# A change to a kernel

A Trainium2 kernel in raw Bass. Each change is traced through the code before it is run; then its result is given, and at the end why.

## The inputs

From the reference program:

~~~python
kernel_name = 'mk_adj_preln_d2_adj_r2_7664bc'
_drawn_inputs = setup_inputs
def setup_inputs(seed: int=0):
    np.random.seed(seed)
    _w = jnp.asarray
    def _rec_inputs():
        import jax
        import jax.numpy as jnp
        _gk = jax.random.key(seed)
        x = 7.22e-05 + 1 * jax.random.normal(jax.random.fold_in(_gk, 1), (2048, 512), jnp.float32)
        _a = jax.random.bernoulli(jax.random.fold_in(_gk, 2), 0.0078125, (2048, 2048))
        _a = jnp.logical_or(_a, jnp.swapaxes(_a, -1, -2))
        _a = jnp.logical_or(_a, jnp.eye(2048, dtype=bool))
        _af = _a.astype(jnp.float32)
        _af = _af * jax.random.uniform(jax.random.fold_in(_gk, 3), (2048, 2048), jnp.float32, 0.05, 1)
        adj = _af
        return (x, adj)
    x, adj = _rec_inputs()
    def _L0_gnn_setup():
        import jax, jax.numpy as jnp
        import numpy as np
        N = 4096
        IN_FEATURES = 512
        OUT_FEATURES = 512
        key = jax.random.key(seed)
        k_x, k_adj, k_w, k_b = jax.random.split(key, 4)
        x = jax.random.normal(k_x, (N, IN_FEATURES), dtype=jnp.float32)
        adj = jax.random.uniform(k_adj, (N, N), dtype=jnp.float32)
        stdv = 1.0 / np.sqrt(OUT_FEATURES)
        weight = jax.random.uniform(k_w, (IN_FEATURES, OUT_FEATURES), dtype=jnp.float32, minval=-stdv, maxval=stdv)
        bias = jax.random.uniform(k_b, (OUT_FEATURES,), dtype=jnp.float32, minval=-stdv, maxval=stdv)
        return {'x': x, 'adj': adj, 'weight': weight, 'bias': bias}
    _L0_gnn_all = _L0_gnn_setup()
    _L0_gnn_in = {k: v for k, v in _L0_gnn_all.items() if k in ('weight', 'bias')}
    del _L0_gnn_all
    def _L1_gnn_setup():
        import jax, jax.numpy as jnp
        import numpy as np
        N = 4096
        D = 512
        def adjacent_mat(adj):
            adj = adj + jnp.eye(adj.shape[0], dtype=adj.dtype)
            deg = jnp.sum(adj, axis=1)
            dinv = jnp.where(deg > 0, deg ** (-0.5), 0.0).astype(adj.dtype)
            return dinv[:, None] * adj * dinv[None, :]
        key = jax.random.key(seed)
        k1, k2 = jax.random.split(key)
        x = jax.random.normal(k1, (N, D), dtype=jnp.float32)
        Coefficient2 = 1e-08 * jnp.ones((N, N), dtype=jnp.float32)
        A = jax.random.uniform(k2, (N, N), dtype=jnp.float32)
        return {'x': x, 'Coefficient2': Coefficient2, 'A': A}
    _L1_gnn_all = _L1_gnn_setup()
    _L1_gnn_in = {k: v for k, v in _L1_gnn_all.items() if k in ()}
    del _L1_gnn_all
    return {'x': x, 'adj': adj, 'L0_gnn_weight': _L0_gnn_in['weight'], 'L0_gnn_bias': _L0_gnn_in['bias']}
def setup_inputs(seed=0):
    import zlib
    import numpy as np
    out = dict(_drawn_inputs(seed))
    spreads = {}
    factors = {'L0_gnn_bias': 8.0}
    for name, (base, spread) in spreads.items():
        noise = np.random.default_rng([zlib.crc32(name.encode()), seed]).standard_normal(out[name].shape)
        drawn = base * np.exp(spread * noise) if base else spread * noise
        out[name] = jnp.asarray(drawn.astype(out[name].dtype))
    for name, factor in factors.items():
        out[name] = (out[name] * factor).astype(out[name].dtype)
    return out
~~~

## The kernel

This version passes the check below. Parts that the changes do not touch are left out, as marked.

~~~python
import concourse.bass as bass
from concourse import mybir
from contextlib import ExitStack
def two_layer_graph_conv(nc, x, adj, weight, bias, adj_t_blocks, out):
    fp32 = mybir.dt.float32
    fp32r = mybir.dt.float32r
    ALU = mybir.AluOpType
    ACT = mybir.ActivationFunctionType
    P = 128
    B = 32
    G = P // B
    N, D = x.shape
    NT = N // P
    ND = D // P
    W = N // G
    H = NT // 2
    S = 4
    EPS = 1e-5
    WARM_UP = 7
    FILL = 3
    HEAD_BLOCKS = 10
    SPLIT2, SPLIT3 = NT, NT + 2 * NT
    TILE2, TILE3 = NT, 2 * NT
    x_rows = x.rearrange("(q t a) d -> q a t d", q=G, a=B)
    out_rows = out.rearrange("(q t a) d -> q a t d", q=G, a=B)
    adj_src = adj.rearrange("(c t b) (q j) -> q t b c j", c=G, b=B, q=G)
    adj_half = adj.rearrange("(r k a) (q h m) -> h r k a q m", r=G, a=B, q=G, h=2)
    kept_half = adj_t_blocks.rearrange("(h t) p (k m) -> h k p t m", h=2, m=P)
    ctx = ExitStack()
    with ctx:
        def sb(name, shape, dt=fp32):
            return ctx.enter_context(nc.sbuf_tensor(name, shape, dt))
        def sem(name):
            return ctx.enter_context(nc.semaphore(name))
        act_hi = sb("act_hi", [P, NT, D], fp32r)
        act_lo = sb("act_lo", [P, NT, D], fp32r)
        nxt = sb("nxt", [P, NT, D])
        res = sb("res", [P, NT, D])
        X_GROUPS = ((0, 1), (1, 2), (2, 3), (3, 4), (4, 6), (6, 8), (8, 12), (12, 16))
        RSTD_GROUPS = ((0, 2), (2, 4), (4, 8), (8, 12), (12, 16))
        blk_hi = sb("blk_hi", [P, 2, N], fp32r)
        blk_lo = sb("blk_lo", [P, 2, N], fp32r)
        nat = sb("nat", [P, 2, N])
        tr = sb("tr", [P, 2, N])
        hT_hi = sb("hT_hi", [P, 2, D], fp32r)
        hT_lo = sb("hT_lo", [P, 2, D], fp32r)
        ident = sb("ident", [P, P])
        ident2 = sb("ident2", [P, P])
        same_row = sb("same_row", [P, G, P])
        row_part = sb("row_part", [P, NT, G])
        col_part = sb("col_part", [P, 2, NT])
        col_sum = sb("col_sum", [P, NT])
        dinv = sb("dinv", [P, NT])
        half_dinv = sb("half_dinv", [P, NT])
        deg = sb("deg", [P, NT])
        deg_pos = sb("deg_pos", [P, NT])
        stats = sb("stats", [P, 6])
        mv = sb("mv", [P, NT, 2])
        neg_mean = sb("neg_mean", [P, NT])
        rt = sb("rt", [P, 5, 2 * NT])
        rstd = rt[:, 4, 0:NT]
        g_scale = sb("g_scale", [P, NT])
        acc = ctx.enter_context(nc.psum_tensor("acc", [P, 8, D], fp32))
        HT, FIRST, SUM, JUNK = 2, 2, 4, (4, 5, 6, 7)
        SUP = (0, 1, 4, 5)
        w_raw, w_hi, w_lo = nat[:, 1, :], blk_hi[:, 1, :], blk_lo[:, 1, :]
        def unit(t, s):
            return t[:, s // 2, (s % 2) * (N // 2):(s % 2 + 1) * (N // 2)]
        s_x = [sem(f"s_x_in{j}") for j in range(len(X_GROUPS))]
        s_w = [sem(f"s_w_loaded{c}") for c in range(ND)]
        s_ident = sem("s_ident")
        s_same = sem("s_same_row")
        s_whi = sem("s_w_hi")
        s_wlo = sem("s_w_lo")
        s_xb = [sem(f"s_x_plus_bias{j}") for j in range(4)]
        s_var = sem("s_var_ready")
        s_root = sem("s_root_ready")
        s_mean = sem("s_neg_mean")
# ... lines 79 to 99 left out
        s_sym = sem("s_sym")
        s_hi_head = sem("s_blk_hi_head")
        s_lo_head = sem("s_blk_lo_head")
        s_bhi = sem("s_blk_hi")
        s_blo = sem("s_blk_lo")
        s_used = sem("s_act_used")
        s_unit = sem("s_unit_done")
        s_acc = sem("s_acc_done")
        s_x1 = sem("s_x1")
        s_h1 = sem("s_h1")
        s_z = sem("s_z")
        s_o = sem("s_o")
        s_dvar = sem("s_deg_ready")
        s_droot = sem("s_deg_root")
        s_ch = sem("s_dve_chain")
        s_out = sem("s_out")
        block = ctx.enter_context(nc.Block())
        @block.sync
        def _(sp):
            def group(q):
                return slice(B * q, B * (q + 1))
            def load_x(j, quarters=range(G)):
                t0, t1 = X_GROUPS[j]
                for q in quarters:
                    sp.dma_start(res[group(q), t0:t1, :], x_rows[q, :, t0:t1, :]).then_inc(s_x[j], 16)
            def load_src(t, par):
                for q in range(G):
                    sp.dma_start(nat[group(q), par, :].rearrange("b (c j) -> b c j", c=G), adj_src[q, t, :, :, :])\
                      .then_inc(s_nat[par], 16)
            load_x(0, (0, 1))
            load_x(1, (0, 1))
            for c in range(ND):
                sp.dma_start(w_raw[:, c * D:(c + 1) * D], weight[c * P:(c + 1) * P, :]).then_inc(s_w[c], 16)
            for j in range(2, len(X_GROUPS)):
                load_x(j)
            load_src(0, 0)
            sp.wait_ge(s_wlo, ND)
            load_src(1, 1)
            def keep(t, par):
                sp.wait_ge(s_trn, t + 1)
                sp.dma_start(adj_t_blocks[t, :, :], tr[:, par, :]).then_inc(s_keep[par], 16)
            def layer1(t, par):
                keep(t, par)
                sp.wait_ge(s_rsum, t + 1)
                load_src(t + 2, par)
            with sp.Fori(0, NT // 2 - 1) as i:
# ... lines 146 to 148 left out
            keep(NT - 1, 1)
            def load_unit(half, k, s):
                for q in range(G):
                    sp.dma_start(unit(nat, s)[group(q), :].rearrange("a (q m) -> a q m", q=G),
                                 adj_half[half, q, k, :, :, :]).then_inc(s_natu[s], 16)
                sp.dma_start(unit(tr, s).rearrange("p (t m) -> p t m", m=P), kept_half[half, k, :, :, :])\
                  .then_inc(s_tru[s], 16)
            for s in range(S):
                par = s // 2
                sp.wait_ge(s_rsum, NT - 1 + par)
                sp.wait_ge(s_keep[par], 16 * (NT // 2))
                sp.wait_ge(s_keep[1], 16 * (H // 2))
                sp.wait_ge(s_blo, NT - 1 + par)
                load_unit(0, s, s)
            def reload_unit(half, k, s):
                sp.wait_ge(s_sym, NT * half + k - S + 1)
                sp.nop(nofuse=True)
                sp.wait_ge(s_blo, SPLIT2 + NT * half + k - S + 1)
                load_unit(half, k, s)
            with sp.Fori(1, NT // S) as i:
                for s in range(S):
                    reload_unit(0, S * i + s, s)
            with sp.Fori(0, NT // S) as i:
                for s in range(S):
                    reload_unit(1, S * i + s, s)
            def load_kept(v, par):
                sp.dma_start(tr[:, par, :], adj_t_blocks[v, :, :]).then_inc(s_tr[par], 16)
            sp.wait_ge(s_blo, SPLIT3 - 2)
            load_kept(0, 0)
            sp.wait_ge(s_blo, SPLIT3)
            load_kept(1, 1)
            def reload_kept(v, par):
                sp.wait_ge(s_blo, SPLIT3 + v - 1)
                load_kept(v, par)
            def store(v, quarters=range(G)):
                sp.wait_ge(s_o, v + 1)
                for q in quarters:
                    sp.dma_start(out_rows[q, :, v, :], res[group(q), v, :]).then_inc(s_out, 16)
            reload_kept(2, 0)
            with sp.Fori(0, NT // 2 - 2) as i:
                reload_kept(2 * i + 3, 1)
                store(2 * i)
                reload_kept(2 * i + 4, 0)
                store(2 * i + 1)
            reload_kept(NT - 1, 1)
            with sp.Fori(NT - 4, NT - 1) as v:
                store(v)
            store(NT - 1, (0, 1))
            sp.wait_ge(s_out, 16 * G * NT)
        @block.gpsimd
        def _(pool):
            nc.gpsimd.memset(ident[:, :], 0.0).then_inc(s_ident, 1)
            nc.gpsimd.memset(ident2[:, :], 0.0).then_inc(s_ident, 1)
            pool.wait_ge(s_ident, 2)
            for m, v in ((ident, 1.0), (ident2, 2.0)):
                nc.gpsimd.affine_select(out=m[:, :], in_=m[:, :], compare_op=ALU.not_equal, fill=v,
                                        base=0, pattern=[[-1, P]], channel_multiplier=1).then_inc(s_ident, 1)
            def add_bias(t0, n):
                for t in range(t0, t0 + n):
                    pool.dma_start(res[:, t, :], bias.rearrange("(a n) -> a n", a=1).broadcast_to([P, D]),
                                   accum_op=ALU.add).then_inc(s_xb[t // 4], 16)
            for t in range(0, NT, 4):
                pool.wait_ge(s_h, t + 4)
                add_bias(t, 4)
            nc.gpsimd.memset(col_sum[:, :], 0.0).then_inc(s_cinit, 1)
            nc.gpsimd.memset(same_row[:, :, :], 0.0).then_inc(s_same, 1)
            pool.wait_ge(s_same, 1)
            for c in range(G):
                for q in range(G):
                    part = same_row[:, c, B * c:B * (c + 1)]
                    nc.gpsimd.affine_select(out=part, in_=part, compare_op=ALU.not_equal, fill=1.0, base=-B * q,
                                            pattern=[[-1, B]], channel_multiplier=1).then_inc(s_same, 1)
                    pool.wait_ge(s_same, 2 + G * c + q)
            def add_cols(t, par):
                pool.wait_ge(s_bhi, t + 1)
                nc.gpsimd.tensor_tensor(col_sum[:, :], col_sum[:, :], col_part[:, par, :], ALU.add)\
                  .then_inc(s_csum, 1)
                pool.wait_ge(s_csum, t + 1)
            pool.wait_ge(s_cinit, 1)
            with pool.Fori(0, NT // 2) as i:
                add_cols(2 * i, 0)
                add_cols(2 * i + 1, 1)
        @block.tensor
        def _(pe):
            def product(dst, w, a, first, last):
                nc.tensor.matmul(dst, w[0], a[0], start=first, stop=False)
                nc.tensor.matmul(dst, w[0], a[1], start=False, stop=False)
                return nc.tensor.matmul(dst, w[1], a[0], start=False, stop=last)
            def transpose_h(t, par, reused=True):
                pe.wait_ge(s_h, t + 1)
                if reused:
                    pe.wait_ge(s_hTlo, t - 1)
                for c in range(ND):
                    ins = nc.tensor.transpose(acc[:, HT + par, c * P:(c + 1) * P],
                                              nxt[:, par, c * P:(c + 1) * P], ident[:, :])
                ins.then_inc(s_hT, 1)
            def support(t, slot, reused=True, between=None):
                par = slot % 2
                pe.wait_ge(s_hThi, t + 1)
# ... lines 248 to 250 left out
                for c in range(ND):
# ... lines 252 to 254 left out
                    ins = product(acc[:, SUP[slot], :], (hT_hi[:, par, k], hT_lo[:, par, k]),
                                  (w_hi[:, n], w_lo[:, n]), c == 0, c == ND - 1)
                ins.then_inc(s_sup, 1)
            def first_pass(t, h, w, chunks, ready=None):
                for c in chunks:
                    if ready is not None:
                        pe.wait_ge(ready, c + 1)
                    ins = nc.tensor.matmul(acc[:, SUP[t], :], h[:, t, c * P:(c + 1) * P], w[:, c * D:(c + 1) * D],
                                           start=c == 0 and h is hT_hi and w is w_hi,
                                           stop=c == ND - 1 and w is w_lo)
                return ins
# ... lines 266 to 286 left out
            def act_tile(k):
                return act_hi[:, k, :], act_lo[:, k, :]
            def aggregate(split, bank, par, fresh=None, release=False, head=False):
                if head:
                    pe.wait_ge(s_lo_head, 1)
                else:
                    pe.wait_ge(s_bhi, split)
                    pe.wait_ge(s_blo, split)
                for k in range(NT):
                    if head and k == HEAD_BLOCKS:
                        pe.wait_ge(s_bhi, split)
                        pe.wait_ge(s_blo, split)
                    if fresh is not None:
                        pe.wait_ge(s_ahi, fresh + k + 1)
                        pe.wait_ge(s_alo, fresh + k + 1)
                    m = slice(k * P, (k + 1) * P)
                    ins = product(acc[:, bank, :], (blk_hi[:, par, m], blk_lo[:, par, m]), act_tile(k),
                                  k == 0, k == NT - 1)
                    if release and k < NT - 1:
                        ins.then_inc(s_used, 1)
                ins.then_inc(s_acc, 1)
            pe.wait_ge(s_ident, 4)
            def idle_products(n):
                for _ in range(n):
                    nc.tensor.matmul(acc[:, SUM, 0:P], ident[:, :], ident[:, :], start=True, stop=True)
# ... lines 312 to 327 left out
            def layer1(t, par):
                pe.wait_ge(s_x1, t - 1)
                aggregate(t + 1, par, par)
# ... lines 331 to 336 left out
            for c in range(G):
                ins = nc.tensor.matmul(acc[:, SUM, 0:NT], same_row[:, c, :], row_part[:, :, c],
                                       start=c == 0, stop=c == G - 1)
            ins.then_inc(s_rtot, 1)
            pe.wait_ge(s_x1, NT - 2)
            aggregate(NT, 1, 1, release=True)
            def unit_products(half, k, s, bank_free=None, done=None):
                u = NT * half + k
                pe.wait_ge(s_bhi, SPLIT2 + u + 1)
                pe.wait_ge(s_blo, SPLIT2 + u + 1)
                if half == 0:
                    pe.wait_ge(s_ahi, NT + k + 1)
                    pe.wait_ge(s_alo, NT + k + 1)
                for i in range(H):
# ... lines 351 to 355 left out
                    if done is not None:
                        ins.then_inc(done, 1)
                if done is None:
                    ins.then_inc(s_unit, 1)
            def free_first(i):
                if (FIRST + i) % 8 == SUM:
                    pe.wait_ge(s_dvar, 1)
                if (FIRST + i) % 8 == 0:
                    pe.wait_ge(s_x1, NT - 1)
                if (FIRST + i) % 8 == 1:
                    pe.wait_ge(s_x1, NT)
            def free_second(i):
                pe.wait_ge(s_z, i + 1)
            for half, bank_free in ((0, free_first), (1, free_second)):
                unit_products(half, 0, 0, bank_free=bank_free)
                with pe.Fori(0, NT // S - 1) as i:
                    for s in range(S):
                        unit_products(half, S * i + s + 1, (s + 1) % S)
                unit_products(half, NT - 3, 1)
                unit_products(half, NT - 2, 2)
                unit_products(half, NT - 1, 3, done=s_acc)
            pe.wait_ge(s_z, H + 1)
            aggregate(SPLIT3 + 1, FIRST, 0, fresh=2 * NT)
            aggregate(SPLIT3 + 2, FIRST + 1, 1)
            with pe.Fori(1, NT // 2) as i:
                pe.wait_ge(s_o, 2 * i - 1)
                aggregate(SPLIT3 + 2 * i + 1, FIRST, 0)
                pe.wait_ge(s_o, 2 * i)
                aggregate(SPLIT3 + 2 * i + 2, FIRST + 1, 1)
        @block.scalar
        def _(act):
            def root(n, c0, c1):
                act.wait_ge(s_var, n)
                nc.scalar.activation(rt[:, 1, c0:c1], rt[:, 0, c0:c1], ACT.Sqrt).then_inc(s_root, 1)
            def center(t):
                act.wait_ge(s_mean, t - 1)
                act.wait_ge(s_hT, t - 1)
                nc.scalar.activation(nxt[:, t % 2, :], res[:, t, :], ACT.Relu, bias=neg_mean[:, t:t + 1])\
                  .then_inc(s_h, 1)
            def split_hT(t, par):
                act.wait_ge(s_hT, t + 1)
                nc.scalar.copy(hT_hi[:, par, :], acc[:, HT + par, :]).then_inc(s_hThi, 1)
            def split_support(t):
                act.wait_ge(s_sup, t + 1)
                act.wait_ge(s_rstd, 1 + [g[0] <= t < g[1] for g in RSTD_GROUPS].index(True))
                nc.scalar.activation(act_hi[:, t, :], acc[:, SUP[t % 4], :], ACT.Copy, scale=rstd[:, t:t + 1])\
                  .then_inc(s_ahi, 1)
            def split_rows(t, par, used=None, blocks=(0, NT), done=None):
                if blocks[1] < NT:
                    act.wait_ge(s_trn_half, (blocks[1] + G - 1) // G)
                else:
                    act.wait_ge(s_trn, t + 1)
                if used is not None:
                    act.wait_ge(s_acc, used)
                    act.wait_ge(s_csum, t - 1)
                for k in range(*blocks):
                    m = slice(k * P, (k + 1) * P)
                    ins = nc.scalar.activation(blk_hi[:, par, m], tr[:, par, m], ACT.Copy,
                                               accum_out=col_part[:, par, k:k + 1])
                ins.then_inc(s_bhi if done is None else done, 1)
            def sum_rows(t, par, loads, quarters=range(G)):
                act.wait_ge(s_nat[par], 16 * G * loads)
                if not isinstance(t, int) or t > 0:
# ... lines 419 to 422 left out
                if quarters[-1] == G - 1:
                    ins.then_inc(s_rsum, 1)
            def center1(t):
                act.wait_ge(s_mean, NT - 2 + t + 1)
                nc.scalar.activation(nxt[:, t, :], res[:, t, :], ACT.Relu, bias=neg_mean[:, bass.ds(t, 1)])\
                  .then_inc(s_h1, 1)
            def split_weight(c):
                act.wait_ge(s_w[c], 16)
                n = slice(c * D, (c + 1) * D)
                nc.scalar.copy(w_hi[:, n], w_raw[:, n]).then_inc(s_whi, 1)
            for j in range(2):
                for q in (2, 3):
                    act.dma_start(res[B * q:B * (q + 1), j, :], x_rows[q, :, j, :]).then_inc(s_x[j], 16)
            act.wait_ge(s_ident, 4)
            nc.scalar.activation(rt[:, 1, 2 * NT - 1:], ident2[:, 0:1], ACT.Sqrt)
# ... lines 438 to 449 left out
            HEAD_STEPS = {11: (0, 2), 12: (2, 4), 13: (4, 6), 14: (6, HEAD_BLOCKS)}
# ... lines 451 to 480 left out
            def split_unit(u, s, used):
                act.wait_ge(s_sym, u + 1)
                act.wait_ge(*used)
                nc.scalar.copy(unit(blk_hi, s), unit(tr, s)).then_inc(s_bhi, 1)
            def split_g(k, used=None, last=False):
                if used is not None:
                    act.wait_ge(s_used, used)
                act.wait_ge(s_h1, k + 1)
                if last:
                    act.wait_ge(s_gscale, 2)
                nc.scalar.activation(act_hi[:, k, :], nxt[:, k, :], ACT.Copy, scale=g_scale[:, bass.ds(k, 1)])\
                  .then_inc(s_ahi, 1)
# ... lines 493 to 513 left out
            def take_z(u, bank):
                act.wait_ge(s_acc, TILE2 + u + 1)
                nc.scalar.activation(nxt[:, u, :], acc[:, bank % 8, :], ACT.Copy,
                                     scale=half_dinv[:, bass.ds(u, 1)]).then_inc(s_z, 1)
            for s in range(S - 1):
                split_unit(NT + s, s, (s_unit, NT - S + s + 1))
# ... lines 520 to 526 left out
            def split_z(k):
                act.wait_ge(s_z, k + 1)
                nc.scalar.copy(act_hi[:, k, :], nxt[:, k, :]).then_inc(s_ahi, 1)
            def split_kept(v, par, loads, used):
                act.wait_ge(s_tr[par], 16 * loads)
                act.wait_ge(*used)
                nc.scalar.copy(blk_hi[:, par, :], tr[:, par, :]).then_inc(s_bhi, 1)
            with act.Fori(0, H) as k:
                act.wait_ge(s_unit, NT + k)
                split_z(k)
            split_kept(0, 0, 1, (s_unit, 2 * NT - 3))
            for k in range(H, NT):
                take_z(k, FIRST + k - H)
                if k < NT - 1:
                    act.wait_ge(s_unit, NT + k)
                split_z(k)
            split_kept(1, 1, 1, (s_acc, TILE3))
            with act.Fori(1, NT // 2) as i:
                split_kept(2 * i, 0, i + 1, (s_acc, TILE3 + 2 * i - 1))
                split_kept(2 * i + 1, 1, i + 1, (s_acc, TILE3 + 2 * i))
            act.wait_ge(s_o, NT)
            for q in (2, 3):
                act.dma_start(out_rows[q, :, NT - 1, :], res[B * q:B * (q + 1), NT - 1, :]).then_inc(s_out, 16)
        @block.vector
        def _(dve):
            def chained(ins, n):
                ins.then_inc(s_ch, 1)
                dve.wait_ge(s_ch, n)
            def tile_stats(t, n):
                chained(nc.vector.bn_stats(stats[:, :], res[:, t, :]), n + 1)
                chained(nc.vector.bn_aggr(mv[:, t, :], stats[:, :]), n + 2)
            def negate_mean(t):
                nc.vector.tensor_scalar(neg_mean[:, bass.ds(t, 1)], mv[:, t, 0:1], -1.0, None, ALU.mult)\
                  .then_inc(s_mean, 1)
            def inv_root(c, n):
                v, r, a, b = rt[:, 0, c], rt[:, 1, c], rt[:, 2, c], rt[:, 3, c]
                chained(nc.vector.reciprocal(r, r), n + 1)
                chained(nc.vector.tensor_tensor(a, r, r, ALU.mult), n + 2)
                chained(nc.vector.scalar_tensor_tensor(b, a, -0.5, v, ALU.mult, ALU.mult), n + 3)
                return nc.vector.scalar_tensor_tensor(rt[:, 4, c], b, 1.5, r, ALU.add, ALU.mult)
            def variance(g):
                t0, t1 = RSTD_GROUPS[g]
                nc.vector.tensor_scalar(rt[:, 0, t0:t1], mv[:, t0:t1, 1], EPS, None, ALU.add).then_inc(s_var, 1)
            def inv_std(g, n):
                dve.wait_ge(s_root, g + 1)
                inv_root(slice(*RSTD_GROUPS[g]), n).then_inc(s_rstd, 1)
            def split_hT(t, par):
                dve.wait_ge(s_hThi, t + 1)
                nc.vector.tensor_tensor(hT_lo[:, par, :], acc[:, HT + par, :], hT_hi[:, par, :].bitcast(fp32),
                                        ALU.subtract).then_inc(s_hTlo, 1)
            def split_support(t):
                dve.wait_ge(s_ahi, t + 1)
                nc.vector.scalar_tensor_tensor(act_lo[:, t, :], acc[:, SUP[t % 4], :], rstd[:, t:t + 1],
                                               act_hi[:, t, :].bitcast(fp32), ALU.mult, ALU.subtract).then_inc(s_alo, 1)
            def transpose_rows(t, par, j, blocks=(0, NT)):
                dve.wait_ge(s_nat[par], 16 * G * (j + 1))
                if not isinstance(t, int) or t > 1:
                    dve.wait_ge(s_keep[par], 16 * j)
                    dve.wait_ge(s_blo, t - 1)
                b0, b1 = blocks
                ins = nc.vector.transpose(
                    tr[:, par, b0 * P:b1 * P].rearrange("p (k c b) -> p c k b", c=G, b=B),
                    nat[:, par, :].rearrange("p (c k a) -> p c k a", c=G, a=B)[:, :, b0:b1, :])
                ins.then_inc(s_trn if b1 == NT else s_trn_half, 1)
            def split_block(n, hi, lo, raw):
                dve.wait_ge(s_bhi, n + 1)
                nc.vector.tensor_tensor(lo, raw, hi.bitcast(fp32), ALU.subtract).then_inc(s_blo, 1)
            def split_tile(n, par):
                split_block(n, blk_hi[:, par, :], blk_lo[:, par, :], tr[:, par, :])
            def split_head(t, steps):
                m = slice(0, HEAD_BLOCKS * P)
                dve.wait_ge(s_hi_head, steps)
                nc.vector.tensor_tensor(blk_lo[:, t, m], tr[:, t, m], blk_hi[:, t, m].bitcast(fp32), ALU.subtract)\
                  .then_inc(s_lo_head, 1)
            def split_rest(t):
                m = slice(HEAD_BLOCKS * P, N)
                split_block(t, blk_hi[:, t, m], blk_lo[:, t, m], tr[:, t, m])
            def take_x1(t, par, n):
                dve.wait_ge(s_acc, t + 1)
                nc.vector.tensor_tensor(res[:, t, :], acc[:, par, :], res[:, t, :], ALU.add).then_inc(s_x1, 1)
                dve.wait_ge(s_x1, t + 1)
                tile_stats(t, n)
                negate_mean(t)
            def center(t):
                nc.vector.tensor_scalar(nxt[:, t, :], res[:, t, :], mv[:, t, 0:1], 0.0, ALU.subtract, ALU.max)\
                  .then_inc(s_h, 1)
            def split_weight(c):
                dve.wait_ge(s_whi, c + 1)
                n = slice(c * D, (c + 1) * D)
                nc.vector.tensor_tensor(w_lo[:, n], w_raw[:, n], w_hi[:, n].bitcast(fp32), ALU.subtract)\
                  .then_inc(s_wlo, 1)
            def layer0_stats(t, n):
                if t in [g[0] for g in X_GROUPS]:
                    dve.wait_ge(s_x[[g[0] for g in X_GROUPS].index(t)], 16 * G)
                tile_stats(t, n)
# ... lines 622 to 647 left out
            QUARTERS = {8: 0, 10: 1, 11: 2, 12: 3}
# ... lines 649 to 674 left out
            TILE = 2
            BASE1 = n
            def layer1(t, par, j, n):
                take_x1(t - 1, 1 - par, n)
                transpose_rows(t + 2, par, j + 1)
                split_tile(t + 1, 1 - par)
# ... lines 681 to 703 left out
            def split_unit(u, s):
                split_block(SPLIT2 + u, unit(blk_hi, s), unit(blk_lo, s), unit(tr, s))
            def split_g(k):
                dve.wait_ge(s_ahi, NT + k + 1)
                nc.vector.scalar_tensor_tensor(act_lo[:, k, :], nxt[:, k, :], g_scale[:, bass.ds(k, 1)],
                                               act_hi[:, k, :].bitcast(fp32), ALU.mult, ALU.subtract)\
                  .then_inc(s_alo, 1)
# ... lines 711 to 735 left out
            n += TILE
            nc.vector.tensor_scalar(rt[:, 0, 2 * NT - 1:], mv[:, NT - 1:, 1], EPS, None, ALU.add).then_inc(s_var, 1)
            symmetric(0, 3, 1, 3)
            dve.wait_ge(s_root, 6)
# ... lines 740 to 745 left out
            split_g(3)
            def units(half, j, diag):
                u, loads = NT * half + S * j, NT // S * half + j + 1
                own = [S * j + s - (H if half else 0) if diag else None for s in range(S)]
# ... lines 750 to 758 left out
                units(0, i, False)
            with dve.Fori(0, H // S) as i:
                units(1, i, False)
            with dve.Fori(H // S, NT // S) as i:
                units(1, i, True)
            def split_z(k):
                dve.wait_ge(s_ahi, 2 * NT + k + 1)
                nc.vector.tensor_tensor(act_lo[:, k, :], nxt[:, k, :], act_hi[:, k, :].bitcast(fp32),
                                        ALU.subtract).then_inc(s_alo, 1)
            with dve.Fori(0, H) as k:
                split_z(k)
            split_tile(SPLIT3, 0)
            with dve.Fori(H, NT) as k:
                split_z(k)
            split_tile(SPLIT3 + 1, 1)
            def take_out(v, bank):
                dve.wait_ge(s_acc, TILE3 + v + 1)
                nc.vector.tensor_tensor(res[:, v, :], acc[:, bank, :], res[:, v, :], ALU.add).then_inc(s_o, 1)
            with dve.Fori(1, NT // 2) as i:
                take_out(2 * i - 2, FIRST)
                split_tile(SPLIT3 + 2 * i, 0)
                take_out(2 * i - 1, FIRST + 1)
                split_tile(SPLIT3 + 2 * i + 1, 1)
            take_out(NT - 2, FIRST)
            take_out(NT - 1, FIRST + 1)
_INS = ['x', 'adj', 'L0_gnn_weight', 'L0_gnn_bias']
def kernel(**inputs):
    import numpy as _np
    import concourse.bacc as _bacc
    from concourse import mybir as _mybir
    from concourse.bass_utils import run_bass_kernel_spmd as _run
    nc = _bacc.Bacc("TRN2", target_bir_lowering=False, num_devices=1)
    arrays, args = {}, []
    for name in _INS:
        a = _np.ascontiguousarray(inputs[name])
        arrays[f"in_{name}_dram"] = a
        args.append(nc.dram_tensor(f"in_{name}_dram", a.shape, _mybir.dt.from_np(a.dtype), kind="ExternalInput").ap())
    shape = inputs['x'].shape
    rows = inputs['adj'].shape[0]
    kept = nc.dram_tensor("adj_t_blocks", (rows // 128, 128, rows), _mybir.dt.float32, kind="Internal").ap()
    result = nc.dram_tensor("out_dram", shape, _mybir.dt.float32, kind="ExternalOutput").ap()
    two_layer_graph_conv(nc, *args, kept, result)
    r = _run(nc, [arrays], core_ids=[0])
    return r.results[0]["out_dram"]
~~~

## The check

Each version is built for the chip and then run in the instruction-level simulator with its race detector on. The run must end, and the outputs must be finite and agree with the reference within bounds. A version can fail by a data race, a semaphore race, a deadlock, NaN or inf, wrong values, a read of memory that it has not written, or a refusal by the build. The simulator fills memory that was never written with NaN and refuses most reads of bytes that still belong to an earlier tile.

## Change 1, to the kernel above

~~~diff
--- before.py
+++ after.py
@@ -14,6 +14,8 @@
     ND = D // P
     W = N // G
     H = NT // 2
+    E = D // 2
+    PAIRS = NT // 2 - 1
     S = 4
     EPS = 1e-5
     WARM_UP = 7
@@ -34,19 +36,26 @@
             return ctx.enter_context(nc.semaphore(name))
         act_hi = sb("act_hi", [P, NT, D], fp32r)
         act_lo = sb("act_lo", [P, NT, D], fp32r)
-        nxt = sb("nxt", [P, NT, D])
         res = sb("res", [P, NT, D])
         X_GROUPS = ((0, 1), (1, 2), (2, 3), (3, 4), (4, 6), (6, 8), (8, 12), (12, 16))
         RSTD_GROUPS = ((0, 2), (2, 4), (4, 8), (8, 12), (12, 16))
         blk_hi = sb("blk_hi", [P, 2, N], fp32r)
+        tr = sb("tr", [P, 2, N])
+        with ExitStack() as first_use:
+            nxt = first_use.enter_context(nc.sbuf_tensor("nxt", [P, NT, D], fp32))
+            nat = first_use.enter_context(nc.sbuf_tensor("nat", [P, 2, N], fp32))
+            hT_hi = first_use.enter_context(nc.sbuf_tensor("hT_hi", [P, 2, D], fp32r))
+            hT_lo = first_use.enter_context(nc.sbuf_tensor("hT_lo", [P, 2, D], fp32r))
+            blk_raw = first_use.enter_context(nc.sbuf_tensor("blk_raw", [P, 2, N], fp32))
+        nxt_r = sb("nxt_r", [P, NT, D], fp32r)
+        nat_r = sb("nat_r", [P, 2, N], fp32r)
+        late = [sb("late0", [P, N // 2]), sb("late1", [P, N // 2])]
         blk_lo = sb("blk_lo", [P, 2, N], fp32r)
-        nat = sb("nat", [P, 2, N])
-        tr = sb("tr", [P, 2, N])
-        hT_hi = sb("hT_hi", [P, 2, D], fp32r)
-        hT_lo = sb("hT_lo", [P, 2, D], fp32r)
-        ident = sb("ident", [P, P])
-        ident2 = sb("ident2", [P, P])
-        same_row = sb("same_row", [P, G, P])
+        spare = sb("spare", [P, N // 2])
+        part = sb("part", [P, E])
+        same_row = spare[:, 0:G * P].rearrange("p (c m) -> p c m", c=G)
+        ident = spare[:, G * P:(G + 1) * P]
+        ident2 = spare[:, (G + 1) * P:(G + 2) * P]
         row_part = sb("row_part", [P, NT, G])
         col_part = sb("col_part", [P, 2, NT])
         col_sum = sb("col_sum", [P, NT])
@@ -66,6 +75,57 @@
         w_raw, w_hi, w_lo = nat[:, 1, :], blk_hi[:, 1, :], blk_lo[:, 1, :]
         def unit(t, s):
             return t[:, s // 2, (s % 2) * (N // 2):(s % 2 + 1) * (N // 2)]
+        FORMS = ("M1", "N6", "N7", "M2", "N5", "N4", "N3")
+        SPLIT_Q = SPLIT3 + 2
+        tr_slot = [unit(tr, c) for c in range(S)]
+        homes = [dict(A11=tr_slot[2], A12=tr_slot[3], A21=tr_slot[0], A22=tr_slot[1], P1=spare[:, :],
+                      P2=unit(blk_raw, 1)),
+                 dict(A11=late[0][:, :], A12=late[1][:, :], A21=tr_slot[0], A22=tr_slot[3], P1=spare[:, :],
+                      P2=tr_slot[1], free=tr_slot[2])]
+        for q in range(2, PAIRS):
+            h = homes[q - 1]
+            homes.append(dict(A11=h["A21"], A12=h["A12"], A21=h["free"], A22=h["P2"], P1=h["P1"], P2=h["A22"],
+                              free=h["A11"]))
+        for h in homes:
+            h["P3"], h["P4"] = h["A21"], h["A11"]
+        RAW = dict(M1="A11", N6="P2", N7="P3", M2="A12", N5="P1", N4="A22", N3="P4")
+        OPERAND = dict(M1="B11", N6="T2", N7="T3", M2="B21", N5="T1", N4="T4", N3="B22")
+        def quad_src(q, name):
+            v, h = 2 * q + 2 + (name[1] == "2"), int(name[2]) - 1
+            return adj_t_blocks[v, :, :].rearrange("p (g h n) -> h p g n", g=2, h=2)[h, :, :, :]
+        def in_groups(slot):
+            return slot.rearrange("p (g n) -> p g n", g=2)
+        def pair_bank(q, name):
+            return (G + 7 * q + FORMS.index(name)) % 8
+        def z_tiles(g):
+            return slice(2 * G * g, 2 * G * g + G), slice(2 * G * g + G, 2 * G * (g + 1))
+        def form(name, g):
+            u, l = z_tiles(g)
+            if name == "T1":
+                return act_hi[:, u, E:], act_lo[:, u, E:]
+            if name == "T2":
+                return tuple(nat_r[:, g, h * G * E:(h + 1) * G * E].rearrange("p (i n) -> p i n", n=E)
+                             for h in range(2))
+            k = u if name == "T3" else l
+            return nxt_r[:, k, E:], nxt_r[:, k, 0:E]
+        def raw_form(name, g):
+            u, l = z_tiles(g)
+            if name == "T1":
+                return late[g][:, :].rearrange("p (i n) -> p i n", n=E)
+            if name == "T2":
+                return nat[:, g, G * E:].rearrange("p (i n) -> p i n", n=E)
+            return nxt[:, u if name == "T3" else l, 0:E]
+        def operand(name, j):
+            g, i = j // G, j % G
+            u, l = 2 * G * g + i, 2 * G * g + G + i
+            if name == "B11":
+                return act_hi[:, u, 0:E], act_lo[:, u, 0:E]
+            if name == "B21":
+                return act_hi[:, l, 0:E], act_lo[:, l, 0:E]
+            if name == "B22":
+                return act_hi[:, l, E:], act_lo[:, l, E:]
+            hi, lo = form(name, g)
+            return hi[:, i, :], lo[:, i, :]
         s_x = [sem(f"s_x_in{j}") for j in range(len(X_GROUPS))]
         s_w = [sem(f"s_w_loaded{c}") for c in range(ND)]
         s_ident = sem("s_ident")
@@ -112,6 +172,15 @@
         s_dvar = sem("s_deg_ready")
         s_droot = sem("s_deg_root")
         s_ch = sem("s_dve_chain")
+        s_quad = {a: sem("s_" + a) for a in ("A11", "A12", "A21", "A22")}
+        s_traw = sem("s_t_raw")
+        s_thi = sem("s_t_hi")
+        s_tlo = sem("s_t_lo")
+        s_p1in = sem("s_P1_first_term")
+        s_p = {a: sem("s_" + a) for a in ("P1", "P2", "P3", "P4")}
+        s_form = sem("s_form_done")
+        s_m1 = sem("s_m1_copied")
+        s_taken = sem("s_product_taken")
         s_out = sem("s_out")
         block = ctx.enter_context(nc.Block())
         @block.sync
@@ -177,23 +246,55 @@
             load_kept(0, 0)
             sp.wait_ge(s_blo, SPLIT3)
             load_kept(1, 1)
-            def reload_kept(v, par):
-                sp.wait_ge(s_blo, SPLIT3 + v - 1)
-                load_kept(v, par)
-            def store(v, quarters=range(G)):
-                sp.wait_ge(s_o, v + 1)
+            def store(v, taken, count, quarters=range(G)):
+                sp.wait_ge(taken, count)
                 for q in quarters:
                     sp.dma_start(out_rows[q, :, v, :], res[group(q), v, :]).then_inc(s_out, 16)
-            reload_kept(2, 0)
-            with sp.Fori(0, NT // 2 - 2) as i:
-                reload_kept(2 * i + 3, 1)
-                store(2 * i)
-                reload_kept(2 * i + 4, 0)
-                store(2 * i + 1)
-            reload_kept(NT - 1, 1)
-            with sp.Fori(NT - 4, NT - 1) as v:
-                store(v)
-            store(NT - 1, (0, 1))
+            def load_quad(q, name):
+                sp.dma_start(in_groups(homes[q][name]), quad_src(q, name)).then_inc(s_quad[name], 16)
+            def load_p1(q):
+                sp.dma_start(in_groups(homes[q]["P1"]), quad_src(q, "A21")).then_inc(s_p1in, 16)
+            def wait_low(q, name):
+                sp.wait_ge(s_blo, SPLIT_Q + 7 * q + FORMS.index(name) + 1)
+            sp.wait_ge(s_blo, SPLIT3 + 1)
+            load_quad(0, "A21")
+            load_quad(0, "A22")
+            sp.wait_ge(s_sym, 2 * NT)
+            load_p1(0)
+            sp.wait_ge(s_blo, SPLIT3 + 2)
+            load_quad(0, "A11")
+            load_quad(0, "A12")
+            store(0, s_o, 1)
+            store(1, s_o, 2)
+            wait_low(0, "N7")
+            load_quad(1, "A21")
+            wait_low(0, "M2")
+            sp.wait_ge(s_p["P4"], 1)
+            load_quad(1, "A22")
+            sp.wait_ge(s_tlo, 6)
+            load_quad(1, "A11")
+            sp.wait_ge(s_tlo, 7)
+            load_quad(1, "A12")
+            wait_low(0, "N5")
+            load_p1(1)
+            for q in range(2, PAIRS):
+                wait_low(q - 2, "N3")
+                load_quad(q, "A21")
+                wait_low(q - 1, "N6")
+                sp.wait_ge(s_p["P4"], q)
+                load_quad(q, "A22")
+                store(2 * q - 1, s_taken, 7 * (q - 2) + 6)
+                wait_low(q - 1, "N7")
+                load_quad(q, "A11")
+                store(2 * q - 2, s_taken, 7 * (q - 2) + 7)
+                wait_low(q - 1, "M2")
+                load_quad(q, "A12")
+                wait_low(q - 1, "N5")
+                load_p1(q)
+            store(NT - 3, s_taken, 7 * PAIRS - 8)
+            store(NT - 4, s_taken, 7 * PAIRS - 7)
+            store(NT - 1, s_taken, 7 * PAIRS - 1)
+            store(NT - 2, s_taken, 7 * PAIRS, (0, 1))
             sp.wait_ge(s_out, 16 * G * NT)
         @block.gpsimd
         def _(pool):
@@ -228,6 +329,13 @@
             with pool.Fori(0, NT // 2) as i:
                 add_cols(2 * i, 0)
                 add_cols(2 * i + 1, 1)
+            def add_quad(q, name, term):
+                pool.dma_start(in_groups(homes[q][name]), quad_src(q, term), accum_op=ALU.add).then_inc(s_p[name], 16)
+            for q in range(PAIRS):
+                pool.wait_ge(s_quad["A21"], 16 * (q + 1))
+                add_quad(q, "P3", "A11")
+                pool.wait_ge(s_p1in, 16 * (q + 1))
+                add_quad(q, "P1", "A22")
         @block.tensor
         def _(pe):
             def product(dst, w, a, first, last):
@@ -377,11 +485,27 @@
             pe.wait_ge(s_z, H + 1)
             aggregate(SPLIT3 + 1, FIRST, 0, fresh=2 * NT)
             aggregate(SPLIT3 + 2, FIRST + 1, 1)
-            with pe.Fori(1, NT // 2) as i:
-                pe.wait_ge(s_o, 2 * i - 1)
-                aggregate(SPLIT3 + 2 * i + 1, FIRST, 0)
-                pe.wait_ge(s_o, 2 * i)
-                aggregate(SPLIT3 + 2 * i + 2, FIRST + 1, 1)
+            def pair_product(q, name):
+                f = 7 * q + FORMS.index(name)
+                if f in (6, 7):
+                    pe.wait_ge(s_o, f - 5)
+                if f >= 8:
+                    pe.wait_ge(s_taken, f - 7)
+                pe.wait_ge(s_bhi, SPLIT_Q + f + 1)
+                pe.wait_ge(s_blo, SPLIT_Q + f + 1)
+                dst = acc[:, pair_bank(q, name), 0:E]
+                for j in range(H):
+                    if q == 0 and j in (0, G) and name in T_READY:
+                        pe.wait_ge(s_tlo, T_READY[name][j // G])
+                    m = slice(j * P, (j + 1) * P)
+                    ins = product(dst, (unit(blk_hi, f % S)[:, m], unit(blk_lo, f % S)[:, m]),
+                                  operand(OPERAND[name], j), j == 0, j == H - 1)
+                ins.then_inc(s_form, 1)
+            T_READY = dict(N6=(1, 4), N7=(2, 5), N5=(6, 7), N4=(3, 8))
+            pe.wait_ge(s_z, NT)
+            for q in range(PAIRS):
+                for name in FORMS:
+                    pair_product(q, name)
         @block.scalar
         def _(act):
             def root(n, c0, c1):
@@ -534,6 +658,12 @@
             with act.Fori(0, H) as k:
                 act.wait_ge(s_unit, NT + k)
                 split_z(k)
+            def split_t(name, g, raws):
+                act.wait_ge(s_traw, raws)
+                nc.scalar.copy(form(name, g)[0], raw_form(name, g)).then_inc(s_thi, 1)
+            split_t("T2", 0, 2)
+            split_t("T3", 0, 3)
+            split_t("T4", 0, 4)
             split_kept(0, 0, 1, (s_unit, 2 * NT - 3))
             for k in range(H, NT):
                 take_z(k, FIRST + k - H)
@@ -541,12 +671,48 @@
                     act.wait_ge(s_unit, NT + k)
                 split_z(k)
             split_kept(1, 1, 1, (s_acc, TILE3))
-            with act.Fori(1, NT // 2) as i:
-                split_kept(2 * i, 0, i + 1, (s_acc, TILE3 + 2 * i - 1))
-                split_kept(2 * i + 1, 1, i + 1, (s_acc, TILE3 + 2 * i))
-            act.wait_ge(s_o, NT)
+            def split_form(q, name):
+                i = FORMS.index(name)
+                f = 7 * q + i
+                raw = RAW[name]
+                if raw in s_quad:
+                    act.wait_ge(s_quad[raw], 16 * (q + 1))
+                elif raw in ("P1", "P3"):
+                    act.wait_ge(s_p[raw], 16 * (q + 1))
+                else:
+                    act.wait_ge(s_p[raw], q + 1)
+                if f < S:
+                    act.wait_ge(s_acc, TILE3 + 1 + f // 2)
+                else:
+                    act.wait_ge(s_form, f - S + 1)
+                nc.scalar.copy(unit(blk_hi, f % S), homes[q][raw]).then_inc(s_bhi, 1)
+            def copy_m1(q):
+                act.wait_ge(s_form, 7 * q + 1)
+                if q > 0:
+                    act.wait_ge(s_taken, 7 * q - 3)
+                nc.scalar.copy(part[:, :], acc[:, pair_bank(q, "M1"), 0:E]).then_inc(s_m1, 1)
+            split_t("T2", 1, 6)
+            split_form(0, "M1")
+            split_form(0, "N6")
+            split_t("T3", 1, 8)
+            split_form(0, "N7")
+            split_form(0, "M2")
+            act.wait_ge(s_acc, TILE3 + 2)
+            split_t("T1", 0, 1)
+            split_t("T1", 1, 5)
+            for q in range(PAIRS):
+                copy_m1(q)
+                split_form(q, "N5")
+                if q == 0:
+                    split_t("T4", 1, 7)
+                split_form(q, "N4")
+                split_form(q, "N3")
+                if q + 1 < PAIRS:
+                    for name in ("M1", "N6", "N7", "M2"):
+                        split_form(q + 1, name)
+            act.wait_ge(s_taken, 7 * PAIRS)
             for q in (2, 3):
-                act.dma_start(out_rows[q, :, NT - 1, :], res[B * q:B * (q + 1), NT - 1, :]).then_inc(s_out, 16)
+                act.dma_start(out_rows[q, :, NT - 2, :], res[B * q:B * (q + 1), NT - 2, :]).then_inc(s_out, 16)
         @block.vector
         def _(dve):
             def chained(ins, n):
@@ -765,8 +931,39 @@
                 dve.wait_ge(s_ahi, 2 * NT + k + 1)
                 nc.vector.tensor_tensor(act_lo[:, k, :], nxt[:, k, :], act_hi[:, k, :].bitcast(fp32),
                                         ALU.subtract).then_inc(s_alo, 1)
+            def first_raw(g):
+                u, l = z_tiles(g)
+                nc.vector.tensor_tensor(raw_form("T1", g), nxt[:, u, 0:E], nxt[:, u, E:], ALU.subtract)\
+                  .then_inc(s_traw, 1)
+            def second_raw(g, raws):
+                u, l = z_tiles(g)
+                dve.wait_ge(s_traw, raws)
+                nc.vector.scalar_tensor_tensor(raw_form("T2", g), raw_form("T1", g), -1.0, nxt[:, l, E:],
+                                               ALU.mult, ALU.subtract).then_inc(s_traw, 1)
+            def third_raw(g):
+                u, l = z_tiles(g)
+                nc.vector.tensor_tensor(raw_form("T3", g), nxt[:, l, E:], nxt[:, u, E:], ALU.subtract)\
+                  .then_inc(s_traw, 1)
+            def fourth_raw(g, raws):
+                u, l = z_tiles(g)
+                dve.wait_ge(s_traw, raws)
+                nc.vector.scalar_tensor_tensor(raw_form("T4", g), raw_form("T2", g), -1.0, nxt[:, l, 0:E],
+                                               ALU.mult, ALU.subtract).then_inc(s_traw, 1)
+            def split_t(name, g, n):
+                dve.wait_ge(s_thi, n)
+                if name == "T2":
+                    dve.wait_ge(s_traw, (4, 7)[g])
+                hi, lo = form(name, g)
+                nc.vector.tensor_tensor(lo, raw_form(name, g), hi.bitcast(fp32), ALU.subtract).then_inc(s_tlo, 1)
             with dve.Fori(0, H) as k:
                 split_z(k)
+            first_raw(0)
+            second_raw(0, 1)
+            third_raw(0)
+            fourth_raw(0, 2)
+            split_t("T2", 0, 1)
+            split_t("T3", 0, 2)
+            split_t("T4", 0, 3)
             split_tile(SPLIT3, 0)
             with dve.Fori(H, NT) as k:
                 split_z(k)
@@ -774,13 +971,119 @@
             def take_out(v, bank):
                 dve.wait_ge(s_acc, TILE3 + v + 1)
                 nc.vector.tensor_tensor(res[:, v, :], acc[:, bank, :], res[:, v, :], ALU.add).then_inc(s_o, 1)
-            with dve.Fori(1, NT // 2) as i:
-                take_out(2 * i - 2, FIRST)
-                split_tile(SPLIT3 + 2 * i, 0)
-                take_out(2 * i - 1, FIRST + 1)
-                split_tile(SPLIT3 + 2 * i + 1, 1)
-            take_out(NT - 2, FIRST)
-            take_out(NT - 1, FIRST + 1)
+            def raw_p(q, name):
+                h = homes[q]
+                if name == "P2":
+                    dve.wait_ge(s_quad["A22"], 16 * (q + 1))
+                    dve.wait_ge(s_p["P3"], 16 * (q + 1))
+                    if q == 0:
+                        dve.wait_ge(s_acc, TILE3 + 1)
+                    else:
+                        dve.wait_ge(s_blo, SPLIT_Q + 7 * q - 1)
+                    a, b = h["P3"], h["A22"]
+                else:
+                    dve.wait_ge(s_quad["A12"], 16 * (q + 1))
+                    dve.wait_ge(s_p["P2"], q + 1)
+                    dve.wait_ge(s_blo, SPLIT_Q + 7 * q + 1)
+                    a, b = h["A12"], h["P2"]
+                nc.vector.tensor_tensor(h[name], a, b, ALU.add).then_inc(s_p[name], 1)
+            def split_form(q, name):
+                f = 7 * q + FORMS.index(name)
+                if RAW[name] == "P2":
+                    dve.wait_ge(s_p["P4"], q + 1)
+                split_block(SPLIT_Q + f, unit(blk_hi, f % S), unit(blk_lo, f % S), homes[q][RAW[name]])
+            def done(q, name):
+                dve.wait_ge(s_form, 7 * q + FORMS.index(name) + 1)
+            def product_of(q, name):
+                return acc[:, pair_bank(q, name), 0:E]
+            def upper(q, half):
+                return res[:, 2 * q + 2, half * E:(half + 1) * E]
+            def lower(q, half):
+                return res[:, 2 * q + 3, half * E:(half + 1) * E]
+            def take_u2(q, n):
+                done(q, "N6")
+                chained(nc.vector.tensor_tensor(upper(q, 0), upper(q, 0), product_of(q, "M1"), ALU.add), n + 1)
+                dve.wait_ge(s_m1, q + 1)
+                nc.vector.tensor_tensor(part[:, :], part[:, :], product_of(q, "N6"), ALU.add).then_inc(s_taken, 2)
+                dve.wait_ge(s_taken, 7 * q + 2)
+                chained(nc.vector.tensor_tensor(upper(q, 1), upper(q, 1), part[:, :], ALU.add), n + 2)
+            def take_u3(q, n):
+                done(q, "N7")
+                nc.vector.tensor_tensor(part[:, :], part[:, :], product_of(q, "N7"), ALU.add).then_inc(s_taken, 1)
+                dve.wait_ge(s_taken, 7 * q + 3)
+                low = res[:, 2 * q + 3, :].rearrange("p (h n) -> p h n", h=2)
+                u3 = part[:, :].rearrange("p (h n) -> p h n", h=1).broadcast_to([P, 2, E])
+                chained(nc.vector.tensor_tensor(low, low, u3, ALU.subtract), n + 3)
+            def take_c11(q):
+                done(q, "M2")
+                nc.vector.tensor_tensor(upper(q, 0), upper(q, 0), product_of(q, "M2"), ALU.add).then_inc(s_taken, 1)
+            def take_n5(q):
+                done(q, "N5")
+                nc.vector.tensor_tensor(lower(q, 1), lower(q, 1), product_of(q, "N5"), ALU.subtract)
+                nc.vector.tensor_tensor(upper(q, 1), upper(q, 1), product_of(q, "N5"), ALU.add).then_inc(s_taken, 1)
+            def take_c21(q):
+                done(q, "N4")
+                nc.vector.tensor_tensor(lower(q, 0), lower(q, 0), product_of(q, "N4"), ALU.subtract)                  .then_inc(s_taken, 1)
+            def take_c12(q):
+                done(q, "N3")
+                dve.wait_ge(s_taken, 7 * q + 5)
+                nc.vector.tensor_tensor(upper(q, 1), upper(q, 1), product_of(q, "N3"), ALU.add).then_inc(s_taken, 1)
+            n += 4
+            first_raw(1)
+            second_raw(1, 5)
+            fourth_raw(1, 6)
+            take_out(0, FIRST)
+            split_t("T2", 1, 4)
+            raw_p(0, "P2")
+            split_form(0, "M1")
+            raw_p(0, "P4")
+            split_form(0, "N6")
+            third_raw(1)
+            take_out(1, FIRST + 1)
+            split_t("T3", 1, 5)
+            split_form(0, "N7")
+            split_form(0, "M2")
+            split_t("T1", 0, 6)
+            split_t("T1", 1, 7)
+            split_form(0, "N5")
+            take_u2(0, n)
+            split_form(0, "N4")
+            take_u3(0, n)
+            split_t("T4", 1, 8)
+            split_form(0, "N3")
+            take_n5(0)
+            raw_p(1, "P2")
+            take_c11(0)
+            split_form(1, "M1")
+            take_c21(0)
+            raw_p(1, "P4")
+            split_form(1, "N6")
+            split_form(1, "N7")
+            take_c12(0)
+            split_form(1, "M2")
+            for q in range(1, PAIRS):
+                n += 3
+                more = q + 1 < PAIRS
+                split_form(q, "N5")
+                take_u2(q, n)
+                split_form(q, "N4")
+                take_u3(q, n)
+                split_form(q, "N3")
+                if more:
+                    raw_p(q + 1, "P2")
+                take_c11(q)
+                if more:
+                    split_form(q + 1, "M1")
+                take_n5(q)
+                if more:
+                    raw_p(q + 1, "P4")
+                    split_form(q + 1, "N6")
+                take_c21(q)
+                if more:
+                    split_form(q + 1, "N7")
+                take_c12(q)
+                if more:
+                    split_form(q + 1, "M2")
 _INS = ['x', 'adj', 'L0_gnn_weight', 'L0_gnn_bias']
 def kernel(**inputs):
     import numpy as _np
~~~

### Trace

1. Hunks in order.
- Constants: E=256, PAIRS=7.
- Memory: `nxt`, `nat`, `hT_hi`, `hT_lo`, `blk_raw` are opened and closed; `nxt_r`, `nat_r`, `late0/1`, `blk_lo` follow. `spare` holds `same_row`, `ident`, `ident2`; `part` is new.
- Tables: `FORMS`, `homes`, `form`, `operand`, `pair_bank`. 15 more semaphores.
- sync: quadrant loads, new stores. gpsimd: accumulating DMAs into P3 and P1.
- tensor: 49 half-width products. scalar: `split_t`, `split_form`, `copy_m1`. vector: raw forms, `take_*`.

2. Space per partition. Six 32768/16384 families: act_hi, act_lo, nxt, res = 131072; blk_hi, blk_lo, nat, tr = 65536; hT pair 8192; `spare` 4096; `part` 1024; small tensors 256+128+5·64+24+128+64+640+64 = 1624. The sum is 211544. The Trainium skill's SBUF page gives about 208 KiB usable, so about 1,300 bytes remain, enough for small padding.

3. Overlay. Old sizes 32768, 16384, 4096, 4096, 16384; new sizes the same in the same order. With stack addresses `late0` is `hT_hi`, `late1` is `hT_lo`, and `blk_lo` is `blk_raw`. Every other pair has the same shape, so accesses meet at equal bytes.

4. Does the algebra give the product? With lower rows negated, Winograd's S1=-(A21+A22)=-P1, S2=-P2, S3=P3, S4=P4. T1 is B11-B12 and T2 is -T1-B22, both negated Winograd forms, so N5=P1·T1 and N6=P2·T2 carry the right sign. T4=-T2-B21 is right. Then C11=M1+M2, C12=M1+N6+N5+N3, C21=-(U3)-N4, C22=-(U3)-N5; the `take_*` lines add and subtract exactly these. `quad_src` takes k=8g+4h+i, which matches `z_tiles` and `operand`.

5. T forms. `s_traw`: group 0 gives 1 to 4; group 1 first 5, second 6, fourth 7, third 8. Can T4 of group 1 overwrite `nxt[:, l, E:]` before `third_raw(1)` reads it? `split_t("T4", 1, 7)` alone would allow it, but ScalarE earlier executes `split_t("T3", 1, 8)`, which waits for the third. The in-place T2 low part waits `(4, 7)[g]`, after the fourth form read it. `s_thi` and `s_tlo` both run T2,T3,T4 (0), T2,T3 (1), T1,T1, T4 (1): `T_READY` (1,4), (2,5), (6,7), (3,8) agrees. T1 lands in `act_hi[:, u, E:]` only after `act.wait_ge(s_acc, TILE3 + 2)`, when the second aggregate has read it.

6. Does `third_raw(0)` overwrite z too soon? `split_z(0..7)` on VectorE waits `s_ahi` for each k, so ScalarE's copy is complete, and its own read is covered by the wait for `s_traw` 1 in `second_raw(0, 1)`, ahead of `third_raw(0)`. Tiles 0 to 7 make up group 0. Group 1 raws follow `split_z(8..15)`.

7. `spare`. P1(0) is loaded after `s_sym` 32; `same_row` feeds the row totals and `ident` the first transposes and idle products, all earlier printed uses. `symmetric` and `units` are left out, so any diagonal use there is seen only through `s_sym`. Nothing printed reads them afterwards.

8. Homes, pair 0: A21 slot0, A22 slot1 (after `s_blo` 49); A11 slot2, A12 slot3 (after 50); P2 in `unit(blk_raw, 1)` after `s_acc` 33, when aggregate 1 has finished with blk par 0. P4 overwrites A11 after `s_blo` 51, its low split. N6 is split in place in `blk_lo` unit 1, and `dve.wait_ge(s_p["P4"], q + 1)` holds that until P4 has read P2.

9. Pair 1: A21 to slot0 after 53 (N7(0)); A22 to slot3 after 54 and P4; `late0`, `late1` after `s_tlo` 6, 7; P2 to slot1 after 56 (N4(0)). Pair 2: A21 slot2 after 57 (N3(0)), A22 slot1 after 59 plus P4=2, A11 slot0 after 60, A12 late1 after 61, P2 slot3 after 63. Pair 6 repeats the rotation, since A21(q) takes A11(q-2), released by N3(q-2). Each accumulating DMA starts on the full count of its base load and is counted before the form is split.

10. Form slots. Splits f=0,1 wait `s_acc` 33, f=2,3 wait 34, f≥4 waits `s_form` f-3, which frees unit f%4. `s_bhi` and `s_blo` both follow `FORMS` from 51. Homes and operands have their writers.

11. PSUM. The bank is (4+f)%8. f=0..5 use banks 4,5,6,7,0,1 after `s_z` 16; f=6,7 use banks 2,3 after `s_o` 1,2. f≥8 waits `s_taken` f-7. Pair 0 takes N5 before M2, so count 4 does not prove M2 taken. Does f=11 overwrite bank 7 while `take_c11(0)` reads it? f=11 also waits `s_blo` 62, produced by `split_form(1, "N5")`, which comes behind `take_c11(0)` in VectorE's strict FIFO. Closed by the `s_blo` wait. f=12 waits for 5, by which N5 and M2 are both taken.

12. `copy_m1` on ScalarE and the first add of `take_u2` on VectorE both read the M1 bank; the skill's PSUM page says read against read collides. Before `take_u2(q)`, VectorE runs `split_form(q, "N5")`, whose `s_bhi` increment ScalarE makes after `copy_m1(q)`. With ScalarE FIFO the copy is done, so the two do not overlap.

13. Same-engine dependencies in `take_*`: `part` is waited through `s_taken` 7q+2 and 7q+3; the residual adds through `s_ch`; `take_c12` waits 7q+5, after N5 in both orders. `copy_m1(q)` waits 7q-3, one increment beyond U3(q-1), whose last read of `part` was chained. The `s_ch` base `n += 4` depends on unprinted lines: `inv_root` chains three, and a fourth chained op there would fit; this cannot be confirmed. Per pair three more, `n += 3`, is consistent.

14. Deadlock walk. ScalarE T2(0) waits VectorE raws, which wait only earlier `split_z`. VectorE N6(0) waits ScalarE N6, issued before ScalarE waits `s_traw` 8. PE f=4 needs `s_tlo` 7, produced before `take_u2(0)`. Sync's `store(3)` at q=2 waits `s_taken` 6, whose chain needs only pair 1's loads, already issued; q=6 waits 34 and 35 likewise with pair 5 loaded. The last waits, 41, 42, 48, 49, are reached, and `s_out` gets 16·4·16 with row 14 divided 2+2.

15. Operand rules: each VectorE op has at most one PSUM input and SBUF inputs starting at partition 0; GpSimd uses DMA only; matmul outputs are 256 columns in one bank; matmul operands are written as fp32r. The U3 broadcast is a source repeat.

16. Weighing. No printed line leaves an unordered access, a wait beyond reach or an unwritten read. The riskiest new access is f=11 writing bank 7, closed by `pe.wait_ge(s_blo, SPLIT_Q + f + 1)`. Residual doubts are the hidden `s_ch` count and the use of closed tensor handles. The forecast is a pass.

Verdict before the run: it passes the check (chance of passing: 80 in 100).

### Result

The version failed with a semaphore race.

~~~text
SemaphoreRace: SP (I-536) increments semaphore 170:s_A21 from 32 to 48 and is not ordered after Pool (I-782)'s wait for it >= 32, which can be met by SP (I-525) (incremented it to 32) and also by this update: on hardware the wait may pass after either.
~~~

## Trying a fix

The message says that SP's update of `s_A21` from 32 to 48 is not ordered after Pool's wait for 32. That wait is `pool.wait_ge(s_quad["A21"], 16 * (q + 1))` at q=1; the update is `load_quad(2, "A21")`. Before it SP waits only `wait_low(q - 2, "N3")`, N3 of pair 0, which proves neither the landing of A21 of pair 1 nor Pool's wait. The change's line set this off, and every q from 2 repeats it. The accumulating DMAs share the slip: P3 of pair 2 may raise `s_P3` to 48 with P3 of pair 1 unfinished, while VectorE and ScalarE wait for 32. A repair must order each A21 load after the preceding P3 completion. Waiting there on `s_p["P3"]` covers both semaphores; waiting on `s_quad["A21"]` would cure only the first.

~~~diff
--- before.py
+++ after.py
@@ -280,4 +280,5 @@
             for q in range(2, PAIRS):
                 wait_low(q - 2, "N3")
+                sp.wait_ge(s_p["P3"], 16 * q)
                 load_quad(q, "A21")
                 wait_low(q - 1, "N6")
~~~

P3 of pair q-1 completes only after Pool's wait for 16q, so the next A21 update follows that wait. The next P3 waits for that load, hence follows the earlier P3 increments. The new wait is reachable: it needs A21 of pair q-1 and P1 of pair q-2, both already issued. The other quadrant loads and P1 are ordered by splits of the preceding pair. Left-out chain counts and the overlaid tensors remain the risk. Chance of passing: 82 in 100.

The patched version passed the check.

The pass confirms the added wait and its reach. It does not show the second `s_P3` slip as a separate fault, and nothing was run on a chip. The patch cures the race, and the A21 load of pair q is still issued ahead of SP's waits for the splits of pair q-1. Three corrections: "must order each A21 load after the preceding P3 completion" is too strict, since a wait of SP on `s_quad["A21"]` together with a wait of Pool on `s_p["P3"]` before the next P3 would order both semaphores as well; "waits only" holds within the iteration, since SP made earlier waits, none sufficient; and `s_P3` cannot reach "48 with P3 of pair 1 unfinished": pair 2's increments could instead help fill 32.

## Why change 1 failed

An increment that a wait did not count, but by which it could also be met, must follow that wait or the increments it counted. The one from `load_quad(2, "A21")` followed neither. Before the change, `reload_kept(v, par)` waited for `s_blo` `SPLIT3 + v - 1`, which follows ScalarE's wait for the parity's previous `s_tr` load. The Trainium skill's DMA page shows the harm: a later DMA's engine completions can fill an earlier count, so Pool could accumulate into half-loaded bytes. That is possible, not run, and improbable given the intervening work.

The trace in hindsight. Step 9 went wrong: "Each accumulating DMA starts on the full count of its base load". It took the second full count on `s_A21` to come from pairs 0 and 1 alone. The rest of that sentence, that the accumulating DMA "is counted before the form is split", fails for P3 in the same way, since P3 of pair 2 was not ordered after the wait for 32 or the increments it counted. It checked when each slot is free, that is, memory reuse, and listed "Pair 2: A21 slot2 after 57 (N3(0))" without asking whether 57 proves that Pool had passed its wait.

VectorE's printed order, `split_form(0, "N3")`, `take_n5(0)`, `raw_p(1, "P2")`, shows that it does not.

By contrast, `load_p1(q)` comes after N5(q-1), which consumes P1(q-1), so `s_p1in` is ordered. Step 14 walked the waits for deadlock only, and step 16's list of cleared faults left out semaphore races. Its claim that no printed line leaves an unordered access was false too: if the wait for 32 passes early, the P3 accumulate of pair 1 is not ordered after the load of its base. The patched version keeps the `s_blo` values, homes and banks as the trace recounted them.

To carry over. When successive DMAs share one counting semaphore, check for each new DMA that it is ordered after each consumer's wait for an earlier count, or after the increments which that wait counted; a free destination buffer does not prove it.
